# A change to a kernel

A Trainium2 kernel in raw Bass. Each change is traced through the code before it is run; then its result is given, and at the end why.

## The inputs

From the reference program:

~~~python
kernel_name = 'mk_seq_preln_d2_jaxref_r8_e4fa82'
~~~

The reference program's inputs, by name, type and shape:

~~~text
L0_attn_x: float32 [2, 1024, 256]
L0_attn_norm_w: float32 [256]
L0_attn_norm_b: float32 [256]
L0_attn_x_proj_w: float32 [256, 256]
L0_attn_dt_proj_w: float32 [256, 128]
L0_attn_dt_proj_b: float32 [256]
L0_attn_A_log: float32 [256, 64]
L0_attn_D_param: float32 [256]
L0_attn_out_proj_w: float32 [256, 256]
L0_ffn_Wg: float32 [256, 8]
L0_ffn_w1: float32 [8, 256, 1024]
L0_ffn_w2: float32 [8, 1024, 256]
L1_attn_Wq: float32 [256, 256]
L1_attn_bq: float32 [256]
L1_attn_Wk: float32 [256, 256]
L1_attn_bk: float32 [256]
L1_attn_Wv: float32 [256, 256]
L1_attn_bv: float32 [256]
L1_attn_Wo: float32 [256, 256]
L1_attn_bo: float32 [256]
L1_ffn_w_gate: float32 [1024, 256]
L1_ffn_w_up: float32 [1024, 256]
L1_ffn_w_down: float32 [256, 1024]
~~~

## The kernel

This version passes the check below. Parts that the changes do not touch are left out, as marked.

~~~python
from contextlib import ExitStack
from math import gcd
import numpy as np
import concourse.bass as bass
from concourse import mybir
P = 128
F32 = mybir.dt.float32
BF16 = mybir.dt.bfloat16
U32 = mybir.dt.uint32
ALU = mybir.AluOpType
ACT = mybir.ActivationFunctionType
AX = mybir.AxisListType
BATCH, SEQ, D = 2, 1024, 256
TOK = BATCH * SEQ
TILES = TOK // P
DH = D // P
RANK, STATE, CSPAN = 128, 64, 64
EXPERTS, FF = 8, 1024
CAP = -(-5 * TOK * 2 // (4 * EXPERTS))
SLOTS = EXPERTS * CAP
ST = CAP // P
FT = FF // P
HEADS, DK = 16, 16
EPS = 1e-5
class Queue:
    def __init__(self, q):
        self.q, self.met = q, {}
    def wait_ge(self, sem, value):
        if value > self.met.get(id(sem), 0):
            self.q.wait_ge(sem, value)
            self.met[id(sem)] = value
class Tally:
    def __init__(self, sem):
        self.sem, self.n = sem, 0
    def up(self, by=1):
        self.n += by
        return by
class Kit:
    def __init__(self, nc, ctx):
        self.nc, self.ctx, self.named = nc, ctx, {}
        self.pe, self.act, self.dve = Queue(nc.tensor), Queue(nc.scalar), Queue(nc.vector)
        self.pool, self.sp = Queue(nc.gpsimd), Queue(nc.sync)
        psum = ctx.enter_context(nc.psum_tensor("psum", [P, 8 * 512], F32))
        self.psum = psum
        self.banks = [psum[:, 512 * i:512 * (i + 1)] for i in range(8)]
        self.products = [0] * 8
        self.dve_own = Tally(self.sem("dve_own"))
        self.act_own = Tally(self.sem("act_own"))
    def sem(self, name):
        if name not in self.named:
            self.named[name] = self.ctx.enter_context(self.nc.semaphore("s_" + name))
        return self.named[name]
    def sb(self, name, shape, dt=F32, ctx=None):
        return (ctx or self.ctx).enter_context(self.nc.sbuf_tensor(name, shape, dt))
    def dram(self, name, shape, dt=F32):
        return self.nc.dram_tensor(name, shape, dt).ap()
class BankTable:
    def __init__(self, k, banks, keys):
        self.of, count = {}, k.products
        for u, key in enumerate(keys):
            b = u % banks
            self.of[key] = (b, count[b])
            count[b] += 1
        self.full = [k.sem(f"full{b}") for b in range(banks)]
        self.evac = [k.sem(f"evac{b}") for b in range(banks)]
        self.banks = k.banks
    def bank(self, key):
        return self.banks[self.of[key][0]]
    def is_full(self, key):
        b, n = self.of[key]
        return self.full[b], n + 1
    def is_evac(self, key):
        b, n = self.of[key]
        return self.evac[b], n + 1
    def is_free(self, key):
        b, n = self.of[key]
        return self.evac[b], n
    def fulls(self, key):
        return self.full[self.of[key][0]], 1
    def evacs(self, key):
        return self.evac[self.of[key][0]], 1
T = 64
CHUNKS = TOK // T
CPB = SEQ // T
G = 16
GROUPS = P // G
ROWG = 4
RCH = P // ROWG
LAG = 2
S = 8
BLKS = T // S
DECAY_PAIRS = ((0, 0), (1, 0), (2, 0), (0, 1), (1, 1), (0, 2))
INPUT_PAIRS = ((0, 0), (0, 1), (0, 2), (1, 0), (1, 1), (2, 0))
NP = len(INPUT_PAIRS)
def build(nc, a, out):
    with ExitStack() as ctx:
        k = Kit(nc, ctx)
        sem = k.sem
# ... lines 99 to 105 left out
                 one=k.sb("one", [P, 1]))
# ... lines 107 to 111 left out
        k.pool.q.memset(s["one"][:, :], 1.0).then_inc(sem("ones"), 1)
        with ExitStack() as scan_ctx:
            sb = lambda name, shape, dt=F32: k.sb(name, shape, dt, scan_ctx)
            s |= dict(cmat=sb("cmat", [P, BATCH, CSPAN]), cstat=sb("cstat", [P, CSPAN, 32]),
                      rows=sb("rows", [P, 2, RCH, T], BF16), zero=sb("zero", [P, D]),
                      xdiag=sb("xdiag", [P, 2, BLKS, S, P], BF16), bstat=sb("bstat", [P, 2, BLKS, P], BF16),
                      astat=s["shared"][:, :].bitcast(BF16).rearrange("p (c m) -> p c m", m=P))
            prepare(k, a, s)
            nc.all_engine_barrier()
# ... lines 121 to 123 left out
PREPARE = (("norms", 0), ("norms", 1), ("project", 0), ("project", 1), ("norms", 2), ("split", 0), ("project", 2),
           ("norms", 3), ("split", 1), ("project", 3), ("split", 2), ("split", 3))
def prepare_products():
    for step, blk in PREPARE:
        if step == "project":
            yield from ((kind, blk, dh) for dh in range(DH) for kind in ("xn", "skip"))
            yield from (("delta", blk), ("b", blk))
            if blk % 2 == 0:
                yield ("c", blk)
            yield from (("dt", blk, dh) for dh in range(DH))
        elif step == "split":
            yield from (("tx", blk, u) for u in range(2))
def load_rows(k, s, c):
    buf, t = c % 2, slice(c * T, (c + 1) * T)
    ld = k.sem(f"rows_ld{buf}")
    x_src = s["x_parts_d"][t].rearrange("(b s) i (h d) -> s (i h) b d", s=S, h=DH)
    b_src = s["b_parts_d"][t].rearrange("(b s) i n -> (s i) b n", s=S)
    for at in range(S):
        k.sp.q.dma_start(s["xdiag"][NP * DH * at:NP * DH * (at + 1), buf, :, at, :], x_src[at]).then_inc(ld, 16)
    for dh in range(DH):
        k.sp.q.dma_start(s["bstat"][dh:S * NP * DH:DH, buf, :, STATE * dh:STATE * (dh + 1)], b_src).then_inc(ld, 16)
    for g in range(ROWG):
        src = s["parts_d"][:, :, RCH * g:RCH * (g + 1), t].rearrange("k h p t -> (k h) p t")
        k.sp.q.dma_start(s["rows"][32 * g:32 * g + NP * DH, buf, :, :], src).then_inc(ld, 16)
ROWS_LD = 16 * (S + DH + ROWG)
def prepare(k, a, s):
    pe, act, dve, pool, sp, sem = k.pe, k.act, k.dve, k.pool, k.sp, k.sem
    ident = s["ident"]
    with ExitStack() as ctx:
        sb = lambda name, shape, dt=F32: k.sb(name, shape, dt, ctx)
        xa = sb("xa", [P, TILES, D])
        x1 = sb("x1n", [P, TILES, D])
        xn_t = sb("xn_t", [P, 2, DH, 512])
        skip = sb("skip", [P, 2, DH, 512])
        w_proj = sb("w_proj", [P, DH, 3, P])
        w_dt = sb("w_dt", [P, D])
        delta = sb("delta", [P, 2, 512])
        sp_e = sb("sp_e", [P, 2, DH, 512])
        sp_r = sb("sp_r", [P, 2, DH, 512])
        dt_parts = sb("dt_parts", [P, 2, 3, DH, 512], BF16)
        x_parts = sb("x_parts", [P, 2, 4, 3, D], BF16)
        b_parts = sb("b_parts", [P, 4, 4, 3, STATE], BF16)
        dt_rest = sb("dt_rest", [P, DH, 512])
        x_rest = sb("x_rest", [P, 2, 2, D])
        b_rest = sb("b_rest", [P, 2, 4, STATE])
        stats = sb("stats", [P, TILES, 6])
        mom = sb("mom", [P, TILES, 2])
        sd = sb("sd", [P, TILES])
        rstd = sb("rstd", [P, TILES])
        a_sb = sb("a_sb", [P, DH, STATE])
        a_rest = sb("a_rest", [P, DH, STATE])
        a_parts = sb("a_parts", [P, 3, DH, STATE], BF16)
        x_in = a["x"].rearrange("b (i p) d -> p (b i) d", p=P)
        table = BankTable(k, 8, prepare_products())
        tiles_of = lambda blk: range(4 * blk, 4 * blk + 4)
        t5_of = lambda blk: slice(512 * blk, 512 * blk + 512)
        x_part = lambda blk, u, j: x_parts[:, blk % 2, 2 * u:2 * u + 2, j, :]
        tx_bank = lambda key: table.bank(key).rearrange("p (i d) -> p i d", d=D)
        b_bank = lambda key: table.bank(key)[:, 0:4 * STATE].rearrange("p (i n) -> p i n", n=STATE)
        stored = 16 * (NP * DH + NP + 3)
        def on_sp():
            for blk in range(4):
                sp.q.dma_start(xa[:, 4 * blk:4 * blk + 4, :], x_in[:, 4 * blk:4 * blk + 4, :]).then_inc(sem(f"x_ld{blk}"), 16)
            for step, blk in PREPARE:
                if step == "project":
                    for dh in range(DH):
                        sp.wait_ge(*table.is_evac(("skip", blk, dh)))
                        sp.q.dma_start(s["skip_d"][:, dh, t5_of(blk)], skip[:, blk % 2, dh, :]
                                       ).then_inc(sem(f"spill{blk % 2}"), 16)
                elif step == "split":
                    st = sem(f"parts_st{blk % 2}")
                    x_dst = s["x_parts_d"][t5_of(blk)].rearrange("(i p) m d -> p i m d", p=P)
                    b_dst = s["b_parts_d"][t5_of(blk)].rearrange("(i p) m n -> p i m n", p=P)
                    for j, made in enumerate(("hi", "mid", "lo")):
                        sp.wait_ge(sem("dt_" + made), blk + 1)
                        for m, (moving, _) in enumerate(DECAY_PAIRS):
                            if moving == j:
                                for dh in range(DH):
                                    sp.q.dma_start(s["parts_d"][m, dh, :, t5_of(blk)], dt_parts[:, blk % 2, j, dh, :]
                                                   ).then_inc(st, 16)
                        sp.wait_ge(sem("x_" + made), 2 * blk + 2)
                        for m, (moving, _) in enumerate(INPUT_PAIRS):
                            if moving == j:
                                sp.q.dma_start(x_dst[:, :, m, :], x_parts[:, blk % 2, :, j, :]).then_inc(st, 16)
                    sp.wait_ge(sem("b_lo"), blk + 1)
                    for m, n in ((0, 3), (3, 2), (5, 1)):
                        sp.q.dma_start(b_dst[:, :, m:m + n, :], b_parts[:, blk, :, 0:n, :]).then_inc(st, 16)
                    if blk == 1:
                        sp.wait_ge(sem("parts_st0"), stored)
                        sp.wait_ge(sem("diag_zero"), 1)
                        for c in range(2):
                            load_rows(k, s, c)
            for b in range(2):
                sp.wait_ge(sem(f"spill{b}"), 2 * 16 * DH)
                sp.wait_ge(sem(f"parts_st{b}"), 2 * stored)
            sp.wait_ge(sem("astat_ld"), 16 * ROWG * DH * 3)
        def on_pool():
            pool.q.memset(s["astat"][:, :, :].bitcast(F32), 0.0).then_inc(sem("astat_zero"), 1)
            pool.q.memset(s["zero"][:, :], 0.0)
            pool.q.memset(s["cstat"][:, :, :], 0.0)
# ... lines 224 to 227 left out
            pool.q.memset(s["bstat"][:, :, :, :].bitcast(F32), 0.0)
            pool.q.memset(s["rows"][:, :, :, :].bitcast(F32), 0.0)
            pool.q.memset(s["xdiag"][:, :, :, :, :].bitcast(F32), 0.0).then_inc(sem("diag_zero"), 1)
            pool.wait_ge(sem("a_parts_st"), 48)
            pool.wait_ge(sem("astat_zero"), 1)
            for g in range(ROWG):
                for dh in range(DH):
                    for j, (first, n) in enumerate(((0, 3), (6, 2), (10, 1))):
                        row = 32 * g + first + dh
                        pool.q.dma_start(
                            s["astat"][row:row + 2 * n - 1:2, RCH * g:RCH * (g + 1), dh * STATE:(dh + 1) * STATE],
                            s["decay_parts_d"][j:j + 1, dh, RCH * g:RCH * (g + 1), :].broadcast_to([n, RCH, STATE])
                        ).then_inc(sem("astat_ld"), 16)
        def on_act():
# ... lines 242 to 249 left out
            act.wait_ge(sem("a_neg"), 1)
            act.q.copy(a_parts[:, 0, :, :], a_sb[:, :, :]).then_inc(sem("a_hi"), 1)
            act.wait_ge(sem("a_rest"), 1)
            act.q.copy(a_parts[:, 1, :, :], a_rest[:, :, :]).then_inc(sem("a_mid"), 1)
            act.wait_ge(sem("ones"), 1)
            act.wait_ge(sem("consts"), 32)
            def norms(blk):
                for half in range(2):
                    t = slice(4 * blk, 4 * blk + 4)
                    act.wait_ge(sem("p_mom"), 2 * blk + half + 1)
                    act.q.activation(sd[:, t], mom[:, t, 1], ACT.Sqrt, bias=s["eps"][:, 0:1]).then_inc(sem("p_sd"), 1)
            def project(blk):
# ... lines 262 to 270 left out
                if blk >= 2:
                    act.wait_ge(*table.is_full(("dt", blk - 2, 1)))
                act.q.copy(delta[:, blk % 2, :], table.bank(key)[:, :]).then_inc(*table.evacs(key))
                key = ("b", blk)
                act.wait_ge(*table.is_full(key))
                act.q.copy(b_parts[:, blk, :, 0, :], b_bank(key)).then_inc(sem("b_hi"), 1)
                if blk % 2 == 0:
                    key = ("c", blk)
                    act.wait_ge(*table.is_full(key))
                    act.q.copy(s["cmat"][:, blk // 2, :], table.bank(key)[:, 0:CSPAN]).then_inc(*table.evacs(key))
                if blk >= 2:
                    act.wait_ge(sem("dtx"), blk - 1)
# ... lines 283 to 288 left out
            def split(blk):
# ... lines 290 to 293 left out
                act.q.activation(e, e, ACT.Ln, bias=s["one"][:, 0:1]).then_inc(sem("ln"), 1)
                act.wait_ge(*table.is_evac(("b", blk)))
                act.q.copy(b_parts[:, blk, :, 1, :], b_rest[:, blk % 2, :, :]).then_inc(sem("b_mid"), 1)
                act.wait_ge(sem("dt"), blk + 1)
                if blk >= 2:
                    act.wait_ge(sem(f"parts_st{blk % 2}"), stored)
                act.q.copy(dt_parts[:, blk % 2, 0, :, :], e).then_inc(sem("dt_hi"), 1)
                for u in range(2):
                    key = ("tx", blk, u)
                    act.wait_ge(*table.is_full(key))
                    act.q.copy(x_part(blk, u, 0), tx_bank(key)).then_inc(sem("x_hi"), 1)
                act.wait_ge(sem("dt_rest"), blk + 1)
                act.q.copy(dt_parts[:, blk % 2, 1, :, :], dt_rest[:, :, :]).then_inc(sem("dt_mid"), 1)
                for u in range(2):
                    act.wait_ge(*table.is_evac(("tx", blk, u)))
                    act.q.copy(x_part(blk, u, 1), x_rest[:, u, :, :]).then_inc(sem("x_mid"), 1)
            for step, blk in PREPARE:
                if step == "norms":
                    norms(blk)
                elif step == "project":
                    project(blk)
                else:
                    split(blk)
        def on_dve():
            own = k.dve_own
            dve.wait_ge(sem("a_hi"), 1)
            dve.wait_ge(sem("a_neg"), 1)
            dve.q.tensor_tensor(a_rest[:, :, :], a_sb[:, :, :], a_parts[:, 0, :, :], ALU.subtract).then_inc(sem("a_rest"), 1)
            dve.wait_ge(sem("a_mid"), 1)
            dve.wait_ge(sem("a_rest"), 1)
            dve.q.tensor_tensor(a_parts[:, 2, :, :], a_rest[:, :, :], a_parts[:, 1, :, :], ALU.subtract
                                ).then_inc(sem("a_lo"), 1)
            dve.wait_ge(sem("consts"), 32)
            def norms(blk):
                for half, (src, dst, made) in enumerate(((xa, x1, "x1n"), (x1, xa, "xh"))):
                    tiles = tiles_of(blk)
                    if half == 0:
                        dve.wait_ge(sem(f"x_ld{blk}"), 16)
                    else:
                        dve.wait_ge(sem("x1n"), blk + 1)
                    for i in tiles:
                        ins = dve.q.bn_stats(stats[:, i, :], src[:, i, :])
                    ins.then_inc(own.sem, own.up())
                    dve.wait_ge(own.sem, own.n)
                    for i in tiles:
                        ins = dve.q.bn_aggr(mom[:, i, :], stats[:, i, :])
                    ins.then_inc(sem("p_mom"), 1)
                    t = slice(4 * blk, 4 * blk + 4)
                    dve.wait_ge(sem("p_sd"), 2 * blk + half + 1)
                    dve.q.reciprocal(rstd[:, t], sd[:, t]).then_inc(own.sem, own.up())
                    dve.wait_ge(own.sem, own.n)
                    for i in tiles:
                        ins = dve.q.tensor_scalar(dst[:, i, :], src[:, i, :], mom[:, i, 0:1], rstd[:, i:i + 1],
                                                  ALU.subtract, ALU.mult)
                    ins.then_inc(sem(made), 1)
            def project(blk):
# ... lines 350 to 360 left out
                dve.wait_ge(*table.is_full(key))
                dve.q.tensor_tensor(b_rest[:, blk % 2, :, :], b_bank(key), b_parts[:, blk, :, 0, :], ALU.subtract
                                    ).then_inc(*table.evacs(key))
                if blk >= 2:
# ... lines 365 to 371 left out
            def split(blk):
# ... lines 373 to 382 left out
                dve.q.tensor_tensor(b_parts[:, blk, :, 2, :], b_rest[:, blk % 2, :, :], b_parts[:, blk, :, 1, :],
                                    ALU.subtract).then_inc(sem("b_lo"), 1)
                dve.wait_ge(sem("dt_hi"), blk + 1)
                if blk:
                    dve.wait_ge(sem("dt_lo"), blk)
                    dve.wait_ge(sem("x_lo"), 2 * blk)
                dve.q.tensor_tensor(dt_rest[:, :, :], e, dt_parts[:, blk % 2, 0, :, :], ALU.subtract).then_inc(sem("dt_rest"), 1)
                for u in range(2):
                    key = ("tx", blk, u)
                    dve.wait_ge(sem("x_hi"), 2 * blk + u + 1)
                    dve.wait_ge(*table.is_full(key))
                    dve.q.tensor_tensor(x_rest[:, u, :, :], tx_bank(key), x_part(blk, u, 0), ALU.subtract
                                        ).then_inc(*table.evacs(key))
                dve.wait_ge(sem("dt_mid"), blk + 1)
                dve.wait_ge(sem("dt_rest"), blk + 1)
                dve.q.tensor_tensor(dt_parts[:, blk % 2, 2, :, :], dt_rest[:, :, :], dt_parts[:, blk % 2, 1, :, :], ALU.subtract
                                    ).then_inc(sem("dt_lo"), 1)
                for u in range(2):
                    dve.wait_ge(sem("x_mid"), 2 * blk + u + 1)
                    dve.wait_ge(*table.is_evac(("tx", blk, u)))
                    dve.q.tensor_tensor(x_part(blk, u, 2), x_rest[:, u, :, :], x_part(blk, u, 1), ALU.subtract
                                        ).then_inc(sem("x_lo"), 1)
            for step, blk in PREPARE:
                if step == "norms":
                    norms(blk)
                elif step == "project":
                    project(blk)
                else:
                    split(blk)
        def on_pe():
            pe.wait_ge(sem("consts"), 32)
            pe.wait_ge(sem("w_first"), 48)
            def project(blk):
# ... lines 416 to 446 left out
                for dh in range(DH):
                    key = ("dt", blk, dh)
                    pe.wait_ge(*table.is_free(key))
                    pe.q.matmul(table.bank(key)[:, :], w_dt[:, dh * P:(dh + 1) * P], delta[:, blk % 2, :],
                                start=True, stop=True).then_inc(*table.fulls(key))
            def split(blk):
                pe.wait_ge(sem("dtx"), blk + 1)
                for u in range(2):
                    key = ("tx", blk, u)
                    pe.wait_ge(*table.is_free(key))
                    for n in range(4):
                        i, dh = 2 * u + n // 2, n % 2
                        ins = pe.q.transpose(table.bank(key)[:, n * P:(n + 1) * P],
                                             sp_r[:, blk % 2, dh, i * P:(i + 1) * P], ident[:, :])
                    ins.then_inc(*table.fulls(key))
# ... lines 462 to 471 left out
TOTAL = CHUNKS * GROUPS
NB = 3
NR = 4
HS = 5
CT = P // T
Y_STEPS = ((0, 1, 2), (3, 4, 5), (6, 7), (8, 9), (10, 11), (12, 13), (14, 15))
ROUTED = ((0, 4), (4, 4), (8, 4), (12, 3), (15, 1))
# ... lines 479 to 495 left out
Z_WRITE = {"tr": "xt", "mm": "logit", "rank": "place", "yT": "yt", "proj": "resid"}
Z_DONE = {v: x for x, v in Z_WRITE.items()}
def scan_schedule():
    routing, z, open_z = [], 0, False
    def stamp(name, *args):
        nonlocal z, open_z
        if name in Z_WRITE:
            open_z = True
            return (name, *args, z)
        if name in Z_DONE:
            open_z, z = False, z + 1
            return (name, *args, z - 1)
        return (name, *args)
    def advance():
        if routing:
            blk, steps = routing[0]
            step = next(steps, None)
            if step is None:
                routing.pop(0)
            else:
                for name, *args in step:
                    yield stamp(name, blk, *args)
    def settle():
        while open_z:
            yield from advance()
# ... lines 521 to 536 left out
    for gi in range(TOTAL + GROUPS + LAG + 2):
# ... lines 538 to 548 left out
        for at, what in ((len(Y_STEPS), "a"), (len(Y_STEPS) + 1, "b"), (len(Y_STEPS) + 2, "c")):
# ... lines 550 to 552 left out
        if j == 0 and 1 <= c < CHUNKS - 1:
            yield ("load_parts", c + 1)
        if gi == GROUPS + 1:
            yield ("zero_slots",)
        if gi == TOTAL - 1:
            yield ("load_experts",)
    while routing:
        yield from advance()
def selective_scan(k, a, s):
    pe, act, dve, pool, sp, sem = k.pe, k.act, k.dve, k.pool, k.sp, k.sem
    ident, eps, gates, slots = s["ident"], s["eps"], s["gates"], s["slots"]
    with ExitStack() as ctx:
        sb = lambda name, shape, dt=F32: k.sb(name, shape, dt, ctx)
        h = sb("h", [P, HS, P // 2, T])
        decay = sb("decay", [P, NB, G, T])
# ... lines 568 to 570 left out
        xres = sb("xres", [P, 2, D])
        y_sb = sb("y_sb", [P, 2, P])
        y_t = sb("y_t", [P, DH, P])
        x1o = sb("x1o", [P, NR, D])
# ... lines 575 to 588 left out
        ones = sb("r_ones", [P, NR])
        before = sb("r_before", [P, EXPERTS])
        rows, xdiag, bstat, x_flat = s["rows"], s["xdiag"], s["bstat"], a["x"].rearrange("b s d -> (b s) d")
        bank_a = [k.banks[0], k.banks[1]]
        bank_in = [k.psum[:, 1024:2048], k.psum[:, 2048:3072]]
        bank_y, bank_z = k.banks[6], k.banks[7]
        schedule = list(scan_schedule())
        x1_at = {c: z + 1 for kind, *x in schedule if kind == "resid" for c, z in (x,)}
        half_slot = lambda c, half: (2 * c + half) % HS
        per_d = lambda bank: bank.rearrange("p (d t) -> p d t", t=T)
        flat = lambda t: t.rearrange("p i e -> p (i e)")
        def on_sp():
            def load_epilogue(i):
                if i >= 2:
                    sp.wait_ge(sem("projected"), i - 1)
                    sp.wait_ge(sem("z_free"), x1_at[i - 2])
                sp.q.dma_start(skip[:, i % 2, :, :], s["skip_d"][:, :, i * P:(i + 1) * P]
                               ).then_inc(sem(f"skip_ld{i % 2}"), 16)
                sp.q.dma_start(xres[:, i % 2, :], x_flat[i * P:(i + 1) * P, :]).then_inc(sem(f"xres_ld{i % 2}"), 16)
            load_epilogue(0)
            load_epilogue(1)
            for kind, *x in schedule:
                if kind == "load_parts":
                    c = x[0]
                    sp.wait_ge(sem("prod"), 2 * GROUPS * (c - 1))
                    load_rows(k, s, c)
                elif kind == "load_epilogue":
                    load_epilogue(x[0])
                elif kind == "zero_slots":
                    sp.q.dma_start(s["disp_d"][0:SLOTS, :].rearrange("(p r) d -> p r d", p=P),
                                   s["zero"][:, :].unsqueeze(1).broadcast_to([P, SLOTS // P, D])).then_inc(sem("zeros"), 16)
                    sp.q.dma_start(s["eout_d"][SLOTS:SLOTS + 1, :], s["zero"][0:1, :]).then_inc(sem("zeros"), 16)
                elif kind == "load_experts":
                    sp.wait_ge(sem("prod"), 2 * TOTAL)
                    for e in range(2):
                        for w, name in zip(expert_weights(s["shared"]), ("w1", "w2")):
                            sp.q.dma_start(w[:, e], a[name][e]).then_inc(sem(f"w_expert{e}"), 16)
        def on_pe():
            def stream(gi):
                c, j = divmod(gi, GROUPS)
                pe.wait_ge(sem(f"rows_ld{c % 2}"), ROWS_LD * (c // 2 + 1))
                if gi >= 2:
                    pe.wait_ge(sem("scan"), gi - 1)
                for half in range(2):
                    d = slice(G * j + 8 * half, G * j + 8 * half + 8)
                    for b in range(BLKS):
                        ins = pe.q.matmul(per_d(bank_in[gi % 2])[:, 8 * half:8 * half + 8, S * b:S * (b + 1)],
                                          bstat[0:S * NP * DH, c % 2, b, :],
                                          xdiag[0:S * NP * DH, c % 2, b, :, d].rearrange("p s d -> p d s"),
                                          start=True, stop=True)
                ins.then_inc(sem("inputs"), 1)
                for half in range(2):
                    e = 2 * gi + half
                    if e >= 2:
                        pe.wait_ge(sem("exp"), e - 1)
                    for i in range(8):
                        dp = G * j + 8 * half + i
                        ins = pe.q.matmul(bank_a[half][:, i * T:(i + 1) * T], s["astat"][:, dp, :],
                                          rows[:, c % 2, dp % RCH, :], start=True, stop=True)
                    ins.then_inc(sem("prod"), 1)
            def y(c, js):
                if js[0] == 0:
                    pe.wait_ge(sem("scan"), GROUPS * (c + 1))
                    if c >= CT:
                        pe.wait_ge(sem("y_out"), c // CT)
                    pe.wait_ge(sem("c_placed"), c // CPB + 1)
                first, last = sorted((half_slot(c, 0), half_slot(c, 1)))
                for j in js:
                    for q in range(4):
                        tok = 16 * q + j
                        ins = pe.q.matmul(bank_y[32 * q:32 * q + 32, P * (c % CT):P * (c % CT + 1)
                                                 ].rearrange("p (s d) -> p s d", s=2),
                                          s["cstat"][:, tok, :], h[:, first:last + 1:last - first, :, tok],
                                          start=j == 0, stop=j == 15)
                if js[-1] == 15:
                    ins.then_inc(sem("y"), 1)
            def project_out(c, z):
                pe.wait_ge(sem(f"skip_ld{c % 2}"), 16 * (c // 2 + 1))
                pe.wait_ge(sem("w_out"), 16)
                pe.wait_ge(sem("z_free"), z)
                for dh in range(DH):
                    pe.q.matmul(bank_z[:, 0:256], y_t[:, dh, :], w_out[:, dh, :], start=dh == 0, stop=False)
                    ins = pe.q.matmul(bank_z[:, 0:256], skip[:, c % 2, dh, :], w_out[:, dh, :], start=False, stop=dh == 1)
                ins.then_inc(sem("projected"), 1)
            normed = Tally(sem("r_normed"))
            inds = Tally(sem("r_ind"))
            for kind, *x in schedule:
# ... lines 676 to 679 left out
                elif kind == "yT":
                    c, z = x
                    pe.wait_ge(sem("y_out"), c + 1)
                    pe.wait_ge(sem("z_free"), z)
                    for th in range(2):
                        ins = pe.q.transpose(bank_z[:, th * P:(th + 1) * P], y_sb[:, th, :], ident[:, :])
                    ins.then_inc(sem("yT"), 1)
                elif kind == "proj":
                    project_out(*x)
                elif kind == "tr":
                    blk, i, z = x
                    at = ROUTED[blk][0] % NR
                    pe.wait_ge(normed.sem, blk + 1)
                    pe.wait_ge(sem("route_w"), 48)
                    pe.wait_ge(sem("z_free"), z)
                    for dh in range(DH):
                        ins = pe.q.transpose(bank_z[:, dh * P:(dh + 1) * P], xl[:, at + i, dh * P:(dh + 1) * P], ident[:, :])
                    ins.then_inc(sem("r_xT"), 1)
                elif kind == "mm":
# ... lines 699 to 704 left out
                elif kind == "rank":
# ... lines 706 to 711 left out
                    ind = flat(ind_[:, 0:ROUTED[blk][1], :])
                    pe.q.matmul(bank_z[:, 256:256 + n3], tri[:, 0, :], ind, start=True, stop=True)
                    pe.q.matmul(bank_z[:, 320:320 + n3], tri[:, 1, :], ind, start=True, stop=True
                                ).then_inc(sem("r_rank"), 1)
        def on_act():
            act.q.dma_start(wg[:, :, :], a["w_gate8"]).then_inc(sem("route_w"), 16)
            act.q.dma_start(tri_f[:, :, :], a["c_tri"]).then_inc(sem("route_w"), 16)
            act.q.dma_start(erow[:, :, :], a["c_erow"]).then_inc(sem("route_w"), 16)
            act.q.dma_start(w_out[:, :, :], a["w_out"]).then_inc(sem("w_out"), 16)
            def stream(gi):
                for half in range(2):
                    e = 2 * gi + half
                    act.wait_ge(sem("prod"), e + 1)
                    if gi >= NB:
                        act.wait_ge(sem("scan"), gi - NB + 1)
                    act.q.activation(decay[:, gi % NB, 8 * half:8 * half + 8, :], per_d(bank_a[half]), ACT.Exp
                                     ).then_inc(sem("exp"), 1)
            def place_c(b):
                if b:
                    act.wait_ge(sem("y"), CPB * b)
                for dh in range(DH):
                    r = slice(STATE * dh, STATE * (dh + 1))
                    cst = s["cstat"][r, :, :].rearrange("p (q j) c -> p q (j c)", q=4)
                    ins = act.q.copy(cst[:, :, dh:dh + 34 * 15 + 1:34],
                                     s["cmat"][r, b, :].rearrange("p (q j) -> p q j", q=4))
                ins.then_inc(sem("c_placed"), 1)
            sds, exps, tiles = Tally(sem("r_mom")), Tally(sem("r_sub")), Tally(sem("r_xT"))
            for kind, *x in schedule:
# ... lines 740 to 744 left out
                        place_c(c // CPB)
                elif kind == "y_out":
                    i = x[0]
                    act.wait_ge(sem("y"), CT * (i + 1))
                    if i:
                        act.wait_ge(sem("yT"), i)
                    for th in range(CT):
                        for half in range(2):
                            at = half_slot(CT * i + th, half) > half_slot(CT * i + th, 1 - half)
                            ins = act.q.copy(y_sb[:, th, 64 * half:64 * half + 64],
                                             bank_y[:, P * th + 64 * at:P * th + 64 * at + 64])
                    ins.then_inc(sem("y_out"), 1)
                elif kind == "yt":
                    c, z = x
                    act.wait_ge(sem("yT"), c + 1)
                    if c:
                        act.wait_ge(sem("projected"), c)
                    yts = bank_z[:, 0:256].rearrange("p (th t j) -> p th t j", th=2, j=2)
                    act.q.copy(y_t[:, 0, :].rearrange("p (th t) -> p th t", th=2), yts[:, :, :, 0])
                    act.q.copy(y_t[:, 1, :].rearrange("p (th t) -> p th t", th=2), yts[:, :, :, 1]
                               ).then_inc(sem("z_free"), 1)
                elif kind == "resid":
# ... lines 767 to 774 left out
                elif kind == "xt":
                    tiles.up()
                    act.wait_ge(tiles.sem, tiles.n)
                    act.q.copy(xt[:, :, :].rearrange("p h t -> p (h t)"), bank_z[:, 0:2 * P]).then_inc(sem("z_free"), 1)
                elif kind == "exp":
                    n = ROUTED[x[0]][1]
                    exps.up()
# ... lines 782 to 785 left out
        def on_dve():
            own = k.dve_own
            def settle():
                dve.wait_ge(own.sem, own.n)
            def stream(gi):
                if gi >= LAG:
                    scan(gi - LAG)
            def scan(gi):
                c, j = divmod(gi, GROUPS)
                half, ch = divmod(G * j, P // 2)
                dve.wait_ge(sem("carried"), gi + 1)
                dve.wait_ge(sem("inputs"), gi + 1)
# ... lines 798 to 801 left out
                if c >= 2:
                    dve.wait_ge(sem("y"), c - 2 + half)
                dve.q.tensor_tensor_scan(
                    out=h[:, half_slot(c, half), ch:ch + G, :].rearrange("p d t -> p (d t)"),
                    data0=decay[:, gi % NB, :, :].rearrange("p d t -> p (d t)"), data1=bank_in[gi % 2],
                    initial=0.0, op0=ALU.mult, op1=ALU.add).then_inc(sem("scan"), 1)
            def done(ins):
                ins.then_inc(own.sem, own.up())
# ... lines 810 to 949 left out
        def on_pool():
# ... lines 951 to 955 left out
            for kind, *x in schedule:
                if kind == "stream":
                    gi = x[0]
                    c, j = divmod(gi, GROUPS)
                    first = decay[:, gi % NB, :, 0]
                    pool.wait_ge(sem("exp"), 2 * gi + 2)
                    if c % CPB:
                        pool.wait_ge(sem("scan"), gi - GROUPS + 1)
                        half, ch = divmod(G * j, P // 2)
                        pool.q.tensor_tensor(carry[:, gi % NB, :], first, h[:, half_slot(c - 1, half), ch:ch + G, T - 1],
# ... lines 966 to 984 left out
def expert_weights(shared):
    half = P * P // 4
    return (shared[:, 0:half].rearrange("p (e h f) -> p e h f", e=2, h=DH),
            shared[:, half:].rearrange("p (e f d) -> p e f d", e=2, f=FT))
def experts(k, a, s, ctx, later):
    pe, act, dve, sp, sem = k.pe, k.act, k.dve, k.sp, k.sem
    sb = lambda name, shape, dt=F32: k.sb(name, shape, dt, ctx)
# ... lines 992 to 1004 left out
    table = BankTable(k, 8, order)
    on_act = {key for u, key in enumerate(order) if u % 2 == 0}
    def weights_here(q, e, name):
        if e < 2:
            q.wait_ge(sem(f"w_expert{e}"), 32)
        else:
            q.wait_ge(sem(f"{name}_ld{e % 2}"), 16 * (e // 2))
    def on_pe():
        def transposes(e):
            pe.wait_ge(sem(f"xd_ld{e % 2}"), 16 * (e // 2 + 1))
            for key in t_keys(e):
                _, _, dh, first, n = key
                pe.wait_ge(*table.is_free(key))
                for j in range(n):
                    ins = pe.q.transpose(table.bank(key)[:, j * P:(j + 1) * P],
                                         xd[:, e % 2, first + j, dh * P:(dh + 1) * P], ident[:, :])
                ins.then_inc(*table.fulls(key))
        def up(e):
            weights_here(pe, e, "w1")
            for key in t_keys(e):
                pe.wait_ge(*table.is_evac(key))
            for key in u_keys(e):
                _, _, f, c = key
                pe.wait_ge(*table.is_free(key))
                for dh in range(DH):
                    ins = pe.q.matmul(table.bank(key)[:, 0:half_cap], w1[:, e % 2, dh, f * P:(f + 1) * P],
                                      xdt[:, e % 2, dh, c * half_cap:(c + 1) * half_cap], start=dh == 0, stop=dh == 1)
                ins.then_inc(*table.fulls(key))
        def down(e):
            weights_here(pe, e, "w2")
            for key in u_keys(e):
                pe.wait_ge(*table.is_evac(key))
            for key in d_keys(e):
                st = key[2]
                pe.wait_ge(*table.is_free(key))
                for f in range(FT):
                    ins = pe.q.matmul(table.bank(key)[:, 0:D], hid[:, e % 2, f, st * P:(st + 1) * P],
                                      w2[:, e % 2, f, :], start=f == 0, stop=f == FT - 1)
                ins.then_inc(*table.fulls(key))
# ... lines 1044 to 1049 left out
    def place(key):
        e = key[1]
        if key[0] == "t":
            _, _, dh, first, n = key
            return xdt[:, e % 2, dh, first * P:(first + n) * P], n * P
        if key[0] == "u":
            _, _, f, c = key
            return hid[:, e % 2, f, c * half_cap:(c + 1) * half_cap], half_cap
        return eo[:, e % 2, key[2], :], D
    def wait_room(q, key):
        kind, e = key[0], key[1]
        if e < 2:
            return
        if kind == "t":
            q.wait_ge(*table.is_full(("u", e - 2, FT - 1, 1)))
        elif kind == "u":
            q.wait_ge(*table.is_full(("d", e - 2, ST - 1)))
        else:
            q.wait_ge(sem(f"eo_st{e % 2}"), 16 * (e // 2))
    def on_act_engine():
        for key in order:
            if key in on_act:
                dst, n = place(key)
                wait_room(act, key)
                act.wait_ge(*table.is_full(key))
                if key[0] == "u":
                    act.q.activation(dst, table.bank(key)[:, 0:n], ACT.Relu).then_inc(*table.evacs(key))
                else:
                    act.q.copy(dst, table.bank(key)[:, 0:n]).then_inc(*table.evacs(key))
    def on_dve():
        for key in order:
            if key not in on_act:
                dst, n = place(key)
                wait_room(dve, key)
                dve.wait_ge(*table.is_full(key))
                if key[0] == "u":
                    dve.q.tensor_scalar(dst, table.bank(key)[:, 0:n], 0.0, None, ALU.max).then_inc(*table.evacs(key))
                else:
                    dve.q.tensor_copy(dst, table.bank(key)[:, 0:n]).then_inc(*table.evacs(key))
    def on_sp():
        def load(e):
            if e >= 2:
                sp.wait_ge(*table.is_full(t_keys(e - 2)[-1]))
            sp.q.dma_start(xd[:, e % 2, :, :],
                           s["disp_d"][e * CAP:(e + 1) * CAP, :].rearrange("(s p) d -> p s d", p=P)
                           ).then_inc(sem(f"xd_ld{e % 2}"), 16)
            if e >= 2:
                sp.wait_ge(*table.is_full(u_keys(e - 2)[-1]))
                sp.q.dma_start(w1[:, e % 2, :, :], a["w1"][e]).then_inc(sem(f"w1_ld{e % 2}"), 16)
                sp.wait_ge(*table.is_full(d_keys(e - 2)[-1]))
                sp.q.dma_start(w2[:, e % 2, :, :], a["w2"][e]).then_inc(sem(f"w2_ld{e % 2}"), 16)
        load(0)
        load(1)
        later()
        for e in range(EXPERTS):
            for key in d_keys(e):
                sp.wait_ge(*table.is_evac(key))
            sp.q.dma_start(s["eout_d"][e * CAP:(e + 1) * CAP, :].rearrange("(s p) d -> p s d", p=P),
                           eo[:, e % 2, :, :]).then_inc(sem(f"eo_st{e % 2}"), 16)
            if e + 2 < EXPERTS:
                load(e + 2)
        for e in range(2):
            sp.wait_ge(sem(f"eo_st{e}"), 16 * (EXPERTS // 2))
# ... lines 1113 to 1116 left out
def rest(k, a, out, s):
    with ExitStack() as keep:
        sb = lambda name, shape, dt=F32: k.sb(name, shape, dt, keep)
# ... lines 1120 to 1125 left out
        def later():
            k.sp.q.dma_start(x1[:, :, :], s["x1_d"].rearrange("(i p) d -> p i d", p=P)).then_inc(k.sem("x1_ld"), 16)
            for name, tile in wts.items():
                k.sp.q.dma_start(tile[tuple(slice(None) for _ in tile.shape)], a[name]).then_inc(k.sem("w_rest"), 16)
        with ExitStack() as ctx:
            experts(k, a, s, ctx, later)
# ... lines 1132 to 1134 left out
NT = 4
BLOCKS = TILES // NT
PER_SEQ = TILES // BATCH
SECOND = [("gather", 0), ("gather", 1), ("ready", 0), ("tr", ("a", 0)), ("ready", 1), ("gather", 2), ("gather", 3),
# ... lines 1139 to 1162 left out
def second_layer(k, s, ctx, x1, wts, out):
    pe, act, dve, pool, sp, sem = k.pe, k.act, k.dve, k.pool, k.sp, k.sem
    sb = lambda name, shape, dt=F32: k.sb(name, shape, dt, ctx)
# ... lines 1166 to 1177 left out
    at = sb("at", [P, 2, 2, 512])
# ... lines 1179 to 1185 left out
    table = BankTable(k, 6, second_products())
# ... lines 1187 to 1213 left out
        def combine(blk):
            for n, i in enumerate(tiles_of(blk)):
                dve.wait_ge(sem(f"gather{i % 8}"), 32 * (i // 8 + 1))
                dve.q.scalar_tensor_tensor(xb[:, i, :], got[:, blk % 2, 0, n, :], gates[:, 0, i:i + 1], x1[:, i, :],
                                           ALU.mult, ALU.add).then_inc(own.sem, own.up())
                dve.wait_ge(own.sem, own.n)
                dve.q.scalar_tensor_tensor(xb[:, i, :], got[:, blk % 2, 1, n, :], gates[:, 1, i:i + 1], xb[:, i, :],
                                           ALU.mult, ALU.add).then_inc(sem("x2"), 1)
# ... lines 1222 to 1266 left out
        def heads(b):
            dve.wait_ge(sem("kv_summed"), PER_SEQ * (b + 1))
            if b:
                dve.wait_ge(*table.is_full(("num", 2 * b - 1, 1)))
            for hh in range(2):
                dve.q.tensor_tensor(bd[:, hh, :], bank_kv[hh][:, 0:P], mask[:, :], ALU.mult)
                ins = dve.q.tensor_scalar(kden[:, hh, :], mask[:, :], bank_kv[hh][:, P:P + 1], None, ALU.mult)
            ins.then_inc(sem("heads"), 1)
# ... lines 1275 to 1287 left out
        def attention_out(blk):
            for i in tiles_of(blk):
                key = ("ao", i)
                dve.wait_ge(*table.is_full(key))
                dve.wait_ge(sem("x2b"), i + 1)
                dve.q.tensor_tensor(xb[:, i, :], table.bank(key)[:, 0:D], x1[:, i, :], ALU.add
                                    ).then_inc(*table.evacs(key))
        def gate_up(blk):
            for f in range(FT):
                key = ("g", blk, f, 1)
                dve.wait_ge(*table.is_evac(("g", blk, f, 0)))
                dve.wait_ge(*table.is_full(key))
                if blk >= 2:
                    dve.wait_ge(*table.is_full(("d", NT * (blk - 2) + NT - 1)))
                dve.q.tensor_tensor(gt[:, blk % 2, f, :], table.bank(key)[:, :], sil[:, f % 2, :], ALU.mult
                                    ).then_inc(*table.evacs(key))
        def down(blk):
            for n, i in enumerate(tiles_of(blk)):
                key = ("d", i)
                dve.wait_ge(*table.is_full(key))
                if blk >= 2:
                    dve.wait_ge(sem(f"out_st{blk % 2}"), 32 * (blk // 2))
                dve.q.tensor_tensor(o[:, blk % 2, n, :], table.bank(key)[:, 0:D], xb[:, i, :], ALU.add
                                    ).then_inc(*table.evacs(key))
# ... lines 1312 to 1329 left out
    def on_act():
        act.wait_ge(sem("w_rest"), all_weights)
        act.q.activation(warm[:, :], eps[:, 0:1], ACT.Sqrt)
        def norm(key):
            w, blk, no = int(key[0] == "m"), key[1], norm_no[key]
            t = slice(NT * blk, NT * (blk + 1))
            act.wait_ge(sem("l2_mom"), no + 1)
            act.q.activation(sd[:, w, t], mom[:, w, t, 1], ACT.Sqrt, bias=eps[:, 0:1]).then_inc(sem("l2_sd"), 1)
        def transposes(key):
            no = norm_no[key]
            for dh in range(DH):
                kt = ("t", key, dh)
                act.wait_ge(*table.is_full(kt))
                if no >= 2:
                    kind, blk = key_no[no - 2]
                    act.wait_ge(*table.is_full(("kv", NT * blk + NT - 1) if kind == "a" else ("g", blk, FT - 1, 1)))
                act.q.copy(xt[:, no % 2, dh, :], table.bank(kt)[:, :]).then_inc(*table.evacs(kt))
        for step, x in SECOND:
            if step == "ready":
# ... lines 1349 to 1368 left out
        def transposes(key):
            no = norm_no[key]
            pe.wait_ge(sem("l2_xl"), no + 1)
            for dh in range(DH):
                kt = ("t", key, dh)
                pe.wait_ge(*table.is_free(kt))
                for n in range(NT):
                    ins = pe.q.transpose(table.bank(kt)[:, n * P:(n + 1) * P], xl[:, no % 2, n, dh * P:(dh + 1) * P],
                                         ident[:, :])
                ins.then_inc(*table.fulls(kt))
# ... lines 1379 to 1406 left out
        def attend(blk):
            t5 = slice(512 * blk, 512 * (blk + 1))
            pe.wait_ge(sem("heads"), 512 * blk // SEQ + 1)
            for hh in range(2):
                pe.wait_ge(sem("q_decayed"), 2 * blk + hh + 1)
                for kind, w in (("den", kden), ("num", bd)):
                    key = (kind, blk, hh)
                    pe.wait_ge(*table.is_free(key))
                    pe.q.matmul(table.bank(key)[:, :], w[:, hh, :], qt[:, hh, t5], start=True, stop=True
                                ).then_inc(*table.fulls(key))
        def attention_out(blk):
            for hh in range(2):
                pe.wait_ge(*table.is_evac(("num", blk, hh)))
            for n, i in enumerate(tiles_of(blk)):
                key = ("ao", i)
                pe.wait_ge(*table.is_free(key))
                for hh in range(2):
                    ins = pe.q.matmul(table.bank(key)[:, 0:D], at[:, blk % 2, hh, n * P:(n + 1) * P], wo[:, hh, :],
                                      start=hh == 0, stop=hh == 1)
                ins.then_inc(*table.fulls(key))
        def gate_up(blk):
            u = norm_no["m", blk] % 2
            for dh in range(DH):
                pe.wait_ge(*table.is_evac(("t", ("m", blk), dh)))
            for f in range(FT):
                for j in range(2):
                    key = ("g", blk, f, j)
                    pe.wait_ge(*table.is_free(key))
                    for dh in range(DH):
                        ins = pe.q.matmul(table.bank(key)[:, :], wgu[:, j, dh, f * P:(f + 1) * P], xt[:, u, dh, :],
                                          start=dh == 0, stop=dh == 1)
                    ins.then_inc(*table.fulls(key))
        def down(blk):
            for f in range(FT):
                pe.wait_ge(*table.is_evac(("g", blk, f, 1)))
            for n, i in enumerate(tiles_of(blk)):
                key = ("d", i)
                pe.wait_ge(*table.is_free(key))
                for f in range(FT):
                    ins = pe.q.matmul(table.bank(key)[:, 0:D], gt[:, blk % 2, f, n * P:(n + 1) * P], wd[:, f, :],
                                      start=f == 0, stop=f == FT - 1)
                ins.then_inc(*table.fulls(key))
# ... lines 1449 to 1461 left out
    def on_sp():
        for blk in range(BLOCKS):
            for n in (1, 3):
                i = NT * blk + n
                sp.wait_ge(*table.is_evac(("d", i - 1)))
                sp.wait_ge(*table.is_evac(("d", i)))
                sp.q.dma_start(out_v[:, i - 1:i + 1, :], o[:, blk % 2, n - 1:n + 1, :]
                               ).then_inc(sem(f"out_st{blk % 2}"), 16)
        for b in range(2):
            sp.wait_ge(sem(f"out_st{b}"), 32 * (BLOCKS // 2))
# ... lines 1472 to 1515 left out
def kernel(**inputs):
    import concourse.bacc as bacc
    from concourse.bass_utils import run_bass_kernel_spmd
    arrays = lay_out({k: np.asarray(v) for k, v in inputs.items()})
    nc = bacc.Bacc("TRN2", target_bir_lowering=False, num_devices=1)
    aps = {k: nc.dram_tensor("in_" + k, x.shape, mybir.dt.from_np(x.dtype), kind="ExternalInput").ap()
           for k, x in arrays.items()}
    out = nc.dram_tensor("out", [BATCH, SEQ, D], F32, kind="ExternalOutput").ap()
    build(nc, aps, out)
    r = run_bass_kernel_spmd(nc, [{"in_" + k: x for k, x in arrays.items()}], core_ids=[0])
    return r.results[0]["out"]
~~~

## The check

Each version is built for the chip and then run in the instruction-level simulator with its race detector on. The run must end, and the outputs must be finite and agree with the reference within bounds. A version can fail by a data race, a semaphore race, a deadlock, NaN or inf, wrong values, a read of memory that it has not written, or a refusal by the build. The simulator fills memory that was never written with NaN and refuses most reads of bytes that still belong to an earlier tile. The race detector takes semaphore waits and drains, with what follows from them, as order. Queue order serves between TensorE's matmuls and transposes, except in the row-tile case below; on another engine it does not order a compute instruction's write after an earlier compute instruction's read, whatever the distance. It also counts as data races, when nothing orders them, two engines on one PSUM bank and 32-partition quadrant, reads included; two matmuls from different row tiles of one tiling mode into one bank and quadrant; and two Pool instructions in which different Q7 cores both read or both write the same 16 partitions, the cores being counted from each operand's start partition. A wait on an engine's compute instruction covers its earlier compute instructions. Most reads of SBUF or PSUM bytes last written under another tensor's name are refused, padding included.

## Change 1, to the kernel above

~~~diff
--- before.py
+++ after.py
@@ -595,6 +595,7 @@
         schedule = list(scan_schedule())
         x1_at = {c: z + 1 for kind, *x in schedule if kind == "resid" for c, z in (x,)}
         half_slot = lambda c, half: (2 * c + half) % HS
+        first_d = lambda j, half: 64 * (j // 4) + 32 * half + 8 * (j % 4)
         per_d = lambda bank: bank.rearrange("p (d t) -> p d t", t=T)
         flat = lambda t: t.rearrange("p i e -> p (i e)")
         def on_sp():
@@ -610,7 +611,7 @@
             for kind, *x in schedule:
                 if kind == "load_parts":
                     c = x[0]
-                    sp.wait_ge(sem("prod"), 2 * GROUPS * (c - 1))
+                    sp.wait_ge(sem("prod"), GROUPS * (c - 1))
                     load_rows(k, s, c)
                 elif kind == "load_epilogue":
                     load_epilogue(x[0])
@@ -619,7 +620,7 @@
                                    s["zero"][:, :].unsqueeze(1).broadcast_to([P, SLOTS // P, D])).then_inc(sem("zeros"), 16)
                     sp.q.dma_start(s["eout_d"][SLOTS:SLOTS + 1, :], s["zero"][0:1, :]).then_inc(sem("zeros"), 16)
                 elif kind == "load_experts":
-                    sp.wait_ge(sem("prod"), 2 * TOTAL)
+                    sp.wait_ge(sem("prod"), TOTAL)
                     for e in range(2):
                         for w, name in zip(expert_weights(s["shared"]), ("w1", "w2")):
                             sp.q.dma_start(w[:, e], a[name][e]).then_inc(sem(f"w_expert{e}"), 16)
@@ -630,22 +631,22 @@
                 if gi >= 2:
                     pe.wait_ge(sem("scan"), gi - 1)
                 for half in range(2):
-                    d = slice(G * j + 8 * half, G * j + 8 * half + 8)
+                    d = slice(first_d(j, half), first_d(j, half) + 8)
                     for b in range(BLKS):
                         ins = pe.q.matmul(per_d(bank_in[gi % 2])[:, 8 * half:8 * half + 8, S * b:S * (b + 1)],
                                           bstat[0:S * NP * DH, c % 2, b, :],
                                           xdiag[0:S * NP * DH, c % 2, b, :, d].rearrange("p s d -> p d s"),
                                           start=True, stop=True)
                 ins.then_inc(sem("inputs"), 1)
-                for half in range(2):
-                    e = 2 * gi + half
-                    if e >= 2:
-                        pe.wait_ge(sem("exp"), e - 1)
-                    for i in range(8):
-                        dp = G * j + 8 * half + i
-                        ins = pe.q.matmul(bank_a[half][:, i * T:(i + 1) * T], s["astat"][:, dp, :],
-                                          rows[:, c % 2, dp % RCH, :], start=True, stop=True)
-                    ins.then_inc(sem("prod"), 1)
+                if gi:
+                    pe.wait_ge(sem("exp"), 2 * gi)
+                for i in range(8):
+                    for half in range(2):
+                        g, q = divmod(first_d(j, half) + i, RCH)
+                        strip = slice(32 * g, 32 * (g + 1))
+                        ins = pe.q.matmul(bank_a[half][:, i * T:(i + 1) * T], s["astat"][strip, RCH * g + q, :],
+                                          rows[strip, c % 2, q, :], start=True, stop=True)
+                ins.then_inc(sem("prod"), 1)
             def y(c, js):
                 if js[0] == 0:
                     pe.wait_ge(sem("scan"), GROUPS * (c + 1))
@@ -721,7 +722,7 @@
             def stream(gi):
                 for half in range(2):
                     e = 2 * gi + half
-                    act.wait_ge(sem("prod"), e + 1)
+                    act.wait_ge(sem("prod"), gi + 1)
                     if gi >= NB:
                         act.wait_ge(sem("scan"), gi - NB + 1)
                     act.q.activation(decay[:, gi % NB, 8 * half:8 * half + 8, :], per_d(bank_a[half]), ACT.Exp
@@ -751,8 +752,9 @@
                     for th in range(CT):
                         for half in range(2):
                             at = half_slot(CT * i + th, half) > half_slot(CT * i + th, 1 - half)
-                            ins = act.q.copy(y_sb[:, th, 64 * half:64 * half + 64],
-                                             bank_y[:, P * th + 64 * at:P * th + 64 * at + 64])
+                            ins = act.q.copy(
+                                y_sb[:, th, 64 * half:64 * half + 64].rearrange("p (a b i) -> p b a i", a=2, i=8),
+                                bank_y[:, P * th + 64 * at:P * th + 64 * at + 64].rearrange("p (b a i) -> p b a i", a=2, i=8))
                     ins.then_inc(sem("y_out"), 1)
                 elif kind == "yt":
                     c, z = x
~~~

### Trace

1. Hunks in order.
   - (a) New helper `first_d(j, half)`.
   - (b) The `load_parts` wait on `prod` goes from `2 * GROUPS * (c - 1)` to `GROUPS * (c - 1)`.
   - (c) The `load_experts` wait goes from `2 * TOTAL` to `TOTAL`.
   - (d) PE `stream`: the `xdiag` channel slice becomes `first_d`. The decay products shrink from 128 contraction rows to a 32-row strip of `astat` and `rows`. The halves interleave over banks 0 and 1, with one `exp` wait before and one `prod` increment after.
   - (e) ACT `stream` waits `prod >= gi + 1`.
   - (f) The `y_out` copies permute 64 columns from `bank_y` (bank 6) into `y_sb`.

2. Helper values, with G=16, GROUPS=8, RCH=32.
   - j=0: halves start at 0 and 32. j=3: 24 and 56. j=4: 64 and 96. j=7: 88 and 120.
   - With i in 0..7, j=7 half 1 covers 120..127. Each (j, half) gives eight channels, and the 16 of them cover 0..127 once each.
   - Offset within a 32-block is 8*(j%4)+i, at most 31. So `divmod(first_d + i, RCH)` gives a constant g = 2*(j//4)+half, and q never crosses a block.

3. Does the strip drop a nonzero contribution?
   - `load_rows` writes `s["rows"][32 * g:32 * g + NP * DH, ...]` from `parts_d[:, :, RCH * g:RCH * (g + 1), t]`, so channel RCH*g+q sits only in strip g, rows 0..11, column q.
   - `astat` receives rows `32 * g + first + dh` onward for columns `RCH * g:RCH * (g + 1)` only. Its highest row is first=10, dh=1, offset 11. Everything else in `astat` is zero by `memset(s["astat"]...)`.
   - The old product therefore multiplied the other three strips of `rows` by zeros.
   - Rows 12..31 of each strip come from the Pool zero fills of `rows` and `astat`, ordered by `all_engine_barrier` after `prepare`. The sum is unchanged and no unwritten byte is read.

4. Are the strip operands legal?
   - Both start at partition 32*g in {0, 32, 64, 96} with 32 rows, are bf16, and share the same start. The output starts at partition 0, covers 128 partitions, and is 64 fp32 columns inside one bank.
   - The Trainium skill's TensorE page lists 0/32/64/96 as row-tile starts and describes this slicing for small K. The passing `y` product already has an output start of 96 (q=3) with no tile argument, so positions are derived from operands. That supports, without proving, the row side at 96.
   - The free-dim slices are contiguous, and `astat` columns are 128 wide.

5. Can two row tiles meet in one bank and quadrant?
   - Inside a group, `bank_a[0]` receives only g = 2*(j//4) and `bank_a[1]` only g+1. Interleaving puts the concurrent row tiles into banks 0 and 1 respectively, never one bank.
   - The row tile of bank 0 changes from 0 to 64 between j=3 and j=4, and back to 0 between j=7 and the next chunk's j=0.
   - For gi=4, `pe.wait_ge(sem("exp"), 2 * gi)` demands 8, meaning both activations of groups 0..3. Those of group 3 waited `prod >= 4`, which rises on the last product of group 3 and covers its earlier ones. So every row-tile-0 write of group 3 completed and was read before the first row-tile-64 write of group 4.
   - At gi=8 the same holds with exp >= 16. At the last, gi = TOTAL-1 = 255, it needs exp >= 510. Ordered at every switch.

6. Do the input products collide with the row-tiled ones?
   - They contract 96 rows into banks 2..5 (`psum[:, 1024:3072]`). `y` uses bank 6 and `z` bank 7.
   - None of them shares bank 0 or 1, so the overlap between different tile shapes concerns only separate banks.

7. Could `start=True` lose data, since eight products share a bank?
   - The PSUM page says the flag clears bits over the bank, not data. Each product has `start=True, stop=True` on its own 64 columns and nothing accumulates later. Finite and complete.

8. Counts on `prod`.
   - PE now increments once per group, by 1, so the final value is TOTAL = 32*8 = 256. `load_experts` waits 256, which is reached.
   - `load_parts` for chunk 2 waits 8: groups 0..7 (chunk 0) are done, and chunk 2 reuses buffer 0. The last, chunk 31, waits 240 = 8*30: groups 0..239 cover chunk 29, the former owner of buffer 1.
   - The input products that read `xdiag` and `bstat` precede that group's increment on PE, so they are covered too.
   - ACT group 0 waits 1 and group 255 waits 256. All printed users are adjusted. Whether unprinted lines of `on_dve`, `on_pool` or `on_act` use `prod` is not shown.

9. Deadlock question: PE waits `exp` before either half, where half 0 formerly needed only 2*gi-1.
   - Group gi needs ACT group gi-1, which needs `prod >= gi` (already issued by PE) and `scan >= gi-3` for gi-1 >= 3.
   - Scan gi-4 needs inputs, decay and carry of an earlier group. The old half 1 already waited 2*gi. No new cycle arises. Group 0 skips the wait as before.
   - WAR on bank 1 closes through the same 2*gi value.

10. Is the channel order the same in every operand of the scan?
   - Position 8*half+i of `bank_in`, through the `d` slice, holds channel first_d(j, half)+i. `bank_a[half]` column i holds the same channel, and `decay[:, gi % NB, 8 * half:...]` keeps that position.
   - The scan writes `h[..., ch:ch + G, :]` with ch = 16*(j%4) and slot half j//4, so slot 0 still holds channels 0..63 and slot 1 holds 64..127.
   - The carry multiplies `first` by `h` at the same positions of chunk c-1, which is consistent. Part of `scan` is left out, but the carry shown is positional.

11. Does the output permutation invert this?
   - Position in a 64-block is 16*b + 8*a + i, with b=j%4 and a=inner half. The channel within the block is 32*a + 8*b + i.
   - Source `"p (b a i) -> p b a i"` gives steps 16, 8, 1. Destination `"p (a b i) -> p b a i"` with a=2, i=8 gives b step 8, a step 32, i step 1. Both have shape [128, 4, 2, 8].
   - Check: b=1, a=1, i=0 reads column 24 and writes 40. Group j=1 half 1 starts at first_d=40. Correct.
   - For block 1, j=7: position 48+8=56 goes to 32+24=56, plus 64 gives 120. Correct.
   - ScalarE may read PSUM and write SBUF with these patterns. The waits on `y` and `yT` are unchanged.

12. Weighing. No fault was found. The riskiest access is the switch of row tile in banks 0 and 1 at j=4 and at each chunk start, closed by `pe.wait_ge(sem("exp"), 2 * gi)`. The residual doubt is a builder rule on row start 96 or a hidden user of `prod`. The forecast is a pass.

Verdict before the run: it passes the check (chance of passing: 87 in 100).

### Result

The version passed the check.

## Why change 1 passed

A near version failed with a data race:

~~~text
PsumBankConflict: PSUM bank conflict (core 0): PE WRITE(psum) and the earlier PE WRITE(psum) both use PSUM bank 0, partitions 0-31, and nothing orders them: the earlier instruction is PE instruction #165 and engine PE is only synchronized with PE instructions through #148. PSUM collision: two Tensor Engine matmuls from different row tiles (stationary operands at SBUF partitions 0 and 32, tiling mode 32x128) write the same PSUM bank quadrant (partitions 0-127 and 0-127) without ordering. The PE array runs different row tiles of one tiling mode concurrently; on trn2 this is NRT error 1004 (PSUM_COLLISION) at 4 or more fp32 columns per matmul and silently wrong sums at 1-2 columns.
[cut]
~~~

From that version to this one (the hunks that bear on the fault; 11 others are left out):

~~~diff
--- before.py
+++ after.py
@@ -597,4 +596,5 @@
         x1_at = {c: z + 1 for kind, *x in schedule if kind == "resid" for c, z in (x,)}
         half_slot = lambda c, half: (2 * c + half) % HS
+        first_d = lambda j, half: 64 * (j // 4) + 32 * half + 8 * (j % 4)
         per_d = lambda bank: bank.rearrange("p (d t) -> p d t", t=T)
         flat = lambda t: t.rearrange("p i e -> p (i e)")
@@ -639,14 +639,13 @@
                                           start=True, stop=True)
                 ins.then_inc(sem("inputs"), 1)
-                for half in range(2):
-                    e = 2 * gi + half
-                    if e >= 2:
-                        pe.wait_ge(sem("exp"), e - 1)
-                    for i in range(8):
-                        q, g = divmod(G * j + 8 * half + i, ROWG)
+                if gi:
+                    pe.wait_ge(sem("exp"), 2 * gi)
+                for i in range(8):
+                    for half in range(2):
+                        g, q = divmod(first_d(j, half) + i, RCH)
                         strip = slice(32 * g, 32 * (g + 1))
                         ins = pe.q.matmul(bank_a[half][:, i * T:(i + 1) * T], s["astat"][strip, RCH * g + q, :],
                                           rows[strip, c % 2, q, :], start=True, stop=True)
-                    ins.then_inc(sem("prod"), 1)
+                ins.then_inc(sem("prod"), 1)
             def y(c, js):
                 if js[0] == 0:
~~~

The risk is two row tiles writing one PSUM bank and quadrant with nothing ordering them. The PSUM page states this hazard, and the message agrees.

In this version `g, q = divmod(first_d(j, half) + i, RCH)` gives one strip per (j, half): g = 2*(j//4)+half. Within a group, `bank_a[0]` takes only the even strip and `bank_a[1]` only the odd one. The products of the two halves may overlap, but in different banks.

A bank changes strip only between groups: j=3 to 4, and j=7 to the next chunk's j=0. There `pe.wait_ge(sem("exp"), 2 * gi)` requires both activations of every earlier group. These follow `prod >= gi`, whose increment rides on the last product of the earlier group.

The near version had `q, g = divmod(G * j + 8 * half + i, ROWG)`. Consecutive i therefore cycled g through 0, 1, 2, 3 inside one bank, and no wait stood between the eight products. The message fits: bank 0, stationary operands at partitions 0 and 32, tiling mode 32x128. The pair is likely i=0 and i=1 of group 0, half 0. Sixteen input products lie between #148 and #165 if #165 is the first decay product, which the count allows.

The simulator pass does not settle the chip.

The trace in hindsight. The forecast was right. Step 5 decided it: one strip per bank inside a group, and the `exp` wait at each strip change (8 at gi=4, 16 at gi=8; its 510 at gi=255 is right for the last group, but no strip changes there: the last change is at gi=252, with 504). It worked through bank 0 only; bank 1 changes from 32 to 96 at the same groups, under the same wait.



The pass settles the two doubts of step 12 for this build and simulator: row start 96 was accepted, and no unseen user of `prod` broke the run. Step 8 left unprinted `prod` users open, and step 10 took part of `scan` on trust; step 4 rested partly on an inference from the `y` product's output start.

To carry over. When matmuls are cut to 32-row strips of one tiling mode, list for each PSUM bank and quadrant which strips write it in issue order, and require a wait that covers the earlier strip's products, or an explicit drain, wherever the strip changes.
